# A change to a kernel

A Trainium2 kernel in raw Bass. Each change is traced through the code before it is run; then its result is given, and at the end why.

## The inputs

The reference program's inputs, by name, type and shape:

~~~text
x: float32 [12500, 16]
src: int32 [412500]
dst: int32 [412500]
edge_attr_8: float32 [412500, 8]
edge_weight1: float32 [412500, 1]
L0_gnn_edge_w: float32 [3, 8, 256]
L0_gnn_edge_b: float32 [3, 256]
L0_gnn_root_w: float32 [3, 16, 16]
L0_gnn_root_b: float32 [3, 16]
L0_gnn_bn_gamma: float32 [2, 16]
L0_gnn_bn_beta: float32 [2, 16]
L0_gnn_pred_w: float32 [16, 16]
L0_gnn_pred_b: float32 [16]
L1_gnn_W: float32 [16, 16]
L1_gnn_b: float32 [16]
~~~

## The kernel

This version passes the check below. Parts that the changes do not touch are left out, as marked.

~~~python
# ... lines 1 to 3 stand in the diff
from contextlib import ExitStack
F32, BF16, F16, I32 = mybir.dt.float32, mybir.dt.bfloat16, mybir.dt.float16, mybir.dt.int32
F32R = mybir.dt.float32r
ALU = mybir.AluOpType
ACT = mybir.ActivationFunctionType
AX = mybir.AxisListType
P = 128
N, D, EF, E, LAYERS = 12500, 16, 8, 412500, 3
FB = EF + 1
ROW = FB * D
ZONES = 4
NEAR = 25
NB = ZONES * NEAR
LANES = N // NB
DIGITS = P - LANES
NPAD = NB * P
T = 26
CHUNKS = 124
STREAM = T * CHUNKS
EPAD = P * STREAM
SLOTS = 2
GB = 5
# ... lines 26 to 37 stand in the diff
BANKS = 4
HEAD = 4
ROW_SLOTS = 5
W0, W1, W2 = 104, 64, 62
KEY_LOADS = 3
LOOK = 2 * GB
LOOKS = NB // LOOK
FOUND = GB * W2
PE_EDGES = TP_KEYS * P
FAR = 2.0 ** 90
BIG = 1.5e38
# ... lines 49 to 56 stand in the diff
        self.sem, self.n = sem, 0
def build(nc, io):
    ctx = ExitStack()
    def sb(name, shape, dt=F32):
        return ctx.enter_context(nc.sbuf_tensor(name, shape, dt))
    def sem(name):
        return Count(ctx.enter_context(nc.semaphore(name)))
    def slots(make, name, *a):
        return [make(f"{name}{s}", *a) for s in range(SLOTS)]
    with ctx:
        conv_table = nc.dram_tensor("conv_table", (NPAD, ROW), F32, kind="Internal").ap()
        max_table = nc.dram_tensor("max_table", (NPAD, D), F32, kind="Internal").ap()
        scanned = nc.dram_tensor("scanned", (EPAD, D), F32, kind="Internal").ap()
        key_rows = nc.dram_tensor("key_rows", (1 + DIGITS, CHUNKS, PE_EDGES), F16, kind="Internal").ap()
        key_pairs = key_rows[0, :, :].rearrange("(i s) e -> i (s e)", s=SLOTS)
        digit_pairs = key_rows[1:1 + DIGITS, :, :].rearrange("k (i s) e -> k i (s e)", s=SLOTS)
        conv_rows = conv_table.rearrange("(p b) c -> p b c", p=P)
        scanned_rows = scanned.rearrange("(p t) c -> p (t c)", p=P)
        src = sb("src", [P, STREAM], I32)
        same = sb("same", [P, STREAM], BF16)
        same_first = sb("same_first", [P, CHUNKS])
        x = sb("x_res", [P, NB, D])
        h = sb("h", [P, NB, D])
        agg = sb("agg", [P, NB, D])
        root = sb("root", [P, NB, D])
        tmp = sb("tmp", [P, NB, D])
        ident = sb("ident", [P, P])
# ... lines 84 to 89 left out
        ends_i = sb("ends_i", [P, NB], I32)
        rank = sb("rank", [P, 3, NB])
        rank_i = sb("rank_i", [P, NB], I32)
        node_id = sb("node_id", [P, NB])
# ... lines 94 to 96 left out
        edge_w = sb("edge_w", [LOT, PAIR * ROW])
        stat = sb("stat", [P, NB])
        stat2 = sb("stat2", [P, NB])
# ... lines 100 to 105 left out
        head_hi = sb("head_hi", [P, NB])
        row_i = sb("row_i", [D, 3, P], I32)
        row_m = sb("row_m", [D, 6, P])
        state = sb("state", [P, D])
        state_row = sb("state_row", [D, P])
        carry_row = sb("carry_row", [D, P])
        carry = sb("carry", [P, D + 1])
        carry_hi = sb("carry_hi", [P, NB, D])
        idx = slots(sb, "idx", [P, T], I32)
        G = slots(sb, "gathered", [P, T, ROW])
# ... lines 116 to 122 stand in the diff
        run_pair = sb("run_pair", [P, SLOTS, T, D])
        run = [run_pair[:, s, :, :] for s in range(SLOTS)]
        parts = [sb(f"part{k}", [P, ZONES * NEAR, D], F32R) for k in range(2)]
        zone_lane = sb("zone_lane", [P, ZONES])
        hot_line = sb("hot_line", [P, 2])
        key_pair = sb("key_pair", [P, SLOTS, PE_EDGES], F16)
        keys = [key_pair[:, s, :] for s in range(SLOTS)]
        apart = slots(sb, "apart", [P, PE_EDGES], F16)
        hot_key = slots(sb, "hot_key", [P, ZONES, PE_EDGES], F32R)
        xe = slots(sb, "xe", [P, 2 * LOT])
        xeT = sb("xeT", [LOT, P])
        dst = G[1][:, :, :].rearrange("p t c -> p (t c)")[:, 0:STREAM].bitcast(I32)
        pe_src, pe_tmp = (t[0:CHUNKS, :, :].rearrange("p b d -> p (b d)")[:, 0:PE_EDGES].bitcast(I32)
                          for t in (agg, tmp))
        hs = slots(sb, "hs", [P, P])
        hT = slots(sb, "hT", [P, P])
        rows = slots(sb, "rows", [P, GB, ROW])
# ... lines 140 to 153 left out
        scan = [r[:, :, :].rearrange("p b c -> p (b c)")[:, 0:D * T].rearrange("p (d t) -> p d t", t=T) for r in rows]
        pT = [ctx.enter_context(nc.psum_tensor(f"pT{s}", [P, 512], F32)) for s in range(SLOTS)]
        pY = [ctx.enter_context(nc.psum_tensor(f"pY{s}", [P, 3, 512], F32)) for s in range(SLOTS)]
        pE = [pY[0][:, 0, 0:PAIR * ROW], pY[0][:, 1, 0:PAIR * ROW], pT[0][:, P:P + PAIR * ROW]]
        pA = pT[1]
        pG = [b[:, 0:NEAR * D] for b in (pY[0][:, 2, :], pY[1][:, 0, :], pY[1][:, 1, :], pY[1][:, 2, :])]
# ... lines 160 to 165 left out
        s_free = slots(sem, "s_free")
        s_idx = slots(sem, "s_idx")
        s_run = slots(sem, "s_run")
        s_scan = slots(sem, "s_scan")
        s_flags = slots(sem, "s_flags")
        s_runfree = sem("s_runfree")
        s_step = sem("s_step")
# ... lines 173 to 179 left out
        s_hs = slots(sem, "s_hs")
        s_tr = slots(sem, "s_tr")
        s_hT = slots(sem, "s_hT")
        s_mm = slots(sem, "s_mm")
        s_rows = slots(sem, "s_rows")
        s_keys = sem("s_keys")
        s_hotk = slots(sem, "s_hotk")
        s_gath = sem("s_gath")
        s_pick = sem("s_pick")
# ... lines 189 to 193 left out
        s_pe_factors = sem("s_pe_factors")
        s_multiplied = sem("s_multiplied")
# ... lines 196 to 205 left out
        def gate(eng, who, s, value):
            eng.wait_ge(s.sem, value)
            if who == "pool":
                eng.sem_inc(tick[who].sem, 1)
        def bump(s, n=1):
            s.n += n
            return s.n
        first_loads = [(row_first, io["row_first"]), (rows_two, io["pieces"]), (counting, io["counting"]),
                       (node_id, io["node_id"])]
        node_loads = [(x, io["x"]), (ident, io["ident"]), (conv_w, io["conv_w"][0]), (root, io["digit_rows"])]
        dst_loads = [(dst, io["dst"])]
        loads = [(pe_src, io["pe_src"]), (src, io["src"]), (lanes, io["lanes"]),
# ... lines 218 to 225 left out
        bump(s_in, 16 * len(loads))
        IN_ALL = s_in.n
        FIRST_ALL = bump(s_first, 16 * len(first_loads))
        NODE_ALL = bump(s_x, 16 * len(node_loads))
        DST_ALL = bump(s_dst, 16 * len(dst_loads))
        def step(e, ins):
            ins.then_inc(s_step.sem, 1)
            s_step.n += 1
            e.wait_ge(s_step.sem, s_step.n)
        def tt(e, out, a, b, op):
            return e.tensor_tensor(out, a, b, op)
        INIT_ALL = 2 + 5 * SLOTS
        def vector_start(e):
            for s in range(SLOTS):
# ... lines 240 to 242 left out
                e.memset(pe_attr[s][:, :, :], 1.0).then_inc(s_init.sem, 1)
                e.memset(xe[s][:, :], 0.0).then_inc(s_init.sem, 1)
# ... lines 245 to 252 left out
        def whole_parts(e, out, of, by, middle):
            step(e, e.tensor_scalar(out, of, by, middle, ALU.mult, ALU.add))
            step(e, e.tensor_scalar(out, out, ROUND, None, ALU.add))
            step(e, e.tensor_scalar(out, out, ROUND, None, ALU.subtract))
        def vector_same(e):
# ... lines 258 to 260 left out
            firsts = same[:, :].rearrange("p (c t) -> p c t", t=T)[:, :, 0]
            step(e, e.tensor_copy(same_first[:, :], firsts))
            e.memset(firsts, 0.0).then_inc(s_init.sem, 1)
        def vector_masks(e):
            e.wait_ge(s_in.sem, IN_ALL)
            first, last, prev_last, next_first = (edge_i[:, k:k + 1] for k in range(4))
            tt(e, edge_m[:, 0:1], first, prev_last, ALU.is_equal)
            tt(e, edge_m[:, 1:2], first, last, ALU.is_equal)
            step(e, tt(e, edge_m[:, 2:3], next_first, last, ALU.is_equal))
            step(e, tt(e, edge_m[:, 3:4], edge_m[:, 1:2], edge_m[:, 2:3], ALU.mult))
            step(e, e.tensor_scalar(edge_m[:, 4:5], edge_m[:, 3:4], -1.0, 1.0, ALU.mult, ALU.add))
            whole_parts(e, edge_m[:, 0:1], first, 1.0 / NB, 0.5 / NB - 0.5)
            step(e, e.scalar_tensor_tensor(edge_m[:, 1:2], edge_m[:, 0:1], -float(NB), first, ALU.mult, ALU.add))
            step(e, e.tensor_scalar(head_lo[:, :], lanes[:, :], edge_m[:, 0:1], edge_m[:, 4:5],
                                    ALU.is_equal, ALU.mult))
            step(e, e.tensor_scalar(head_hi[:, :], lanes[:, 0:NB], edge_m[:, 1:2], None, ALU.is_equal))
            rf, rpl, rpf = (row_i[:, k, :] for k in range(3))
            tt(e, row_m[:, 0, :], rf, rpl, ALU.is_equal)
            step(e, tt(e, row_m[:, 1, :], rpf, rpl, ALU.is_equal))
            step(e, tt(e, row_m[:, 2, :], row_m[:, 0, :], row_m[:, 1, :], ALU.mult))
            e.tensor_scalar(row_m[:, 3, :], row_m[:, 0, :], BIG, -BIG, ALU.mult, ALU.add)
            step(e, e.tensor_scalar(row_m[:, 4, :], row_m[:, 2, :], BIG, -BIG, ALU.mult, ALU.add))
            whole = pe_tmp.bitcast(F32)
            whole_parts(e, whole, pe_src, 1.0 / NEAR, 0.5 / NEAR - 0.5)
            e.tensor_copy(apart[0][0:CHUNKS, :], whole).then_inc(s_v.sem, 1)
            step(e, e.scalar_tensor_tensor(pe_src, whole, -float(NEAR), pe_src, ALU.mult, ALU.add))
            e.tensor_scalar(keys[1][0:CHUNKS, :], pe_src, float(ZONES * ZONES), None, ALU.is_ge).then_inc(s_v.sem, 1)
            step(e, e.tensor_scalar(pe_tmp, pe_src, ZONES - 1, None, ALU.bitwise_and))
            e.tensor_copy(apart[1][0:CHUNKS, :], pe_tmp).then_inc(s_v.sem, 1)
            step(e, e.tensor_scalar(pe_src, pe_src, 2, ZONES - 1, ALU.logical_shift_right, ALU.bitwise_and))
            e.tensor_copy(keys[0][0:CHUNKS, :], pe_src).then_inc(s_v.sem, 1)
        on("vector")(vector_start)
        def masks_and_keys():
            on("vector")(vector_masks)
            v = s_v.n
            bump(s_v, 1 + DIGITS)
            def sync_keys(e):
                for k, (n, half) in enumerate(((0, apart[0]), (3, keys[1]), (1, apart[1]), (2, keys[0]))):
                    e.wait_ge(s_v.sem, v + k + 1)
                    e.dma_start(key_rows[n, :, :], half[0:CHUNKS, :]).then_inc(s_keys.sem, 16)
                e.wait_ge(s_keys.sem, 16 * (1 + DIGITS))
# ... lines 302 to 313 left out
        credits("dve", "vector", [s_pick] * BANKS)
        s_pick.n = BANKS
        credits("dve", "vector", [s_multiplied] * 2)
        s_multiplied.n = 2
# ... lines 318 to 324 left out
        def spread(t):
            return t.unsqueeze(2).to_broadcast([P, NB, D])
        def norm_relu():
            a0 = s_a.n
            bump(s_a)
            bump(s_v)
            v0 = s_v.n
            def vec(e):
                step(e, e.tensor_reduce(stat[:, :], x[:, :, :], AX.X, ALU.add))
                step(e, e.tensor_scalar(stat[:, :], stat[:, :], 1.0 / D, None, ALU.mult))
                step(e, tt(e, h[:, :, :], x[:, :, :], spread(stat[:, :]), ALU.subtract))
                step(e, tt(e, tmp[:, :, :], h[:, :, :], h[:, :, :], ALU.mult))
                step(e, e.tensor_reduce(stat2[:, :], tmp[:, :, :], AX.X, ALU.add))
                e.tensor_scalar(stat2[:, :], stat2[:, :], 1.0 / D, LN_EPS, ALU.mult,
# ... lines 339 to 341 left out
                step(e, tt(e, tmp[:, :, :], h[:, :, :], spread(stat2[:, :]), ALU.mult))
# ... lines 343 to 349 left out
        def publish_h():
            bump(s_v)
            on("vector")(lambda e: e.memset(sink[:, :], 0.0).then_inc(s_v.sem, 1))
        def node_product(weights, width, evacuate, wait_weights=None, h_ready=None):
            v_ready = s_v.n if h_ready is None else h_ready
            b = {k: [c.n for c in cs] for k, cs in
                 dict(hs=s_hs, tr=s_tr, hT=s_hT, mm=s_mm, rows=s_rows).items()}
            per_bank = 512 // width if width * GB > 512 else GB
            pieces = [(k, min(per_bank, GB - k)) for k in range(0, GB, per_bank)]
            it = GROUPS // SLOTS
            def act_stage(e, i, s):
                hf = h[:, :, :].rearrange("p b d -> p (b d)")
                e.copy(hs[s][:, 0:GB * D], hf[:, bass.ds((i * SLOTS + s) * GB * D, GB * D)]
                       ).then_inc(s_hs[s].sem, 1)
            def act_pair(e, i, more):
                for s in range(SLOTS):
# ... lines 366 to 369 left out
                    e.copy(hT[s][:, :], pT[s][:, 0:P]).then_inc(s_hT[s].sem, 1)
            def act(e):
# ... lines 372 to 375 left out
                with e.Fori(0, it - 1) as i:
# ... lines 377 to 379 left out
            def pe_turn(e, i, s):
                gate(e, "pe", s_hs[s], i + (b["hs"][s] + 1))
                e.transpose(pT[s][:, 0:P], hs[s][:, :], ident[:, :]).then_inc(s_tr[s].sem, 1)
            def pe_pair(e, i, more):
                for s in range(SLOTS):
# ... lines 385 to 388 left out
                    for n, (k, m) in enumerate(pieces):
                        ins = e.matmul(pY[s][:, n, 0:m * width], hT[s][:, :],
                                       weights[:, k * width:(k + m) * width], start=True, stop=True)
                    ins.then_inc(s_mm[s].sem, 1)
            def pe(e):
                if wait_weights is not None:
# ... lines 395 to 397 left out
                with e.Fori(0, it - 1) as i:
# ... lines 399 to 402 left out
            for cs in (s_hs, s_tr, s_hT, s_mm, s_rows):
                for c in cs:
                    bump(c, it)
        def table_product(wait_weights, h_ready):
            def evacuate(pieces, it, b):
                stored = [sem(f"s_store{len(programs['sync'])}_{r}") for r in range(ROW_SLOTS)]
                flat = root[:, :, :].rearrange("p b d -> p (b d)")
                def vec(e):
                    for g in range(GROUPS):
# ... lines 412 to 415 left out
                        for n, (k, m) in enumerate(pieces):
                            ps = pY[s][:, n, 0:m * CW].rearrange("p (b c) -> p b c", c=CW)
                            e.tensor_copy(row_slots[r][:, k:k + m, :], ps[:, :, 0:ROW])
                            ins = e.tensor_copy(flat[:, g * (GB * D) + k * D:g * (GB * D) + (k + m) * D].rearrange(
                                "p (b d) -> p b d", d=D), ps[:, :, ROW:CW])
                        ins.then_inc(s_rows[s].sem, 1)
# ... lines 422 to 432 left out
                bump(s_tab)
            node_product(conv_w, CW, evacuate, wait_weights, h_ready)
        def residual_product(weights):
            def evacuate(pieces, it, b):
                (k, m), = pieces
                flat = x[:, :, :].rearrange("p b d -> p (b d)")
                def vec(e):
                    with e.Fori(0, it) as i:
                        for s in range(SLOTS):
                            gate(e, "dve", s_mm[s], i + b["mm"][s] + 1)
                            there = flat[:, bass.ds((i * SLOTS + s) * GB * D, GB * D)]
                            e.tensor_tensor(there, there, pY[s][:, 0, 0:GB * D], ALU.add).then_inc(s_rows[s].sem, 1)
                on("vector")(vec)
            node_product(weights, D, evacuate)
        def pool_gather(name, table, width, steps, iters, ready):
            got = slots(sem, f"s_got_{name}")
            b_idx = [c.n for c in s_idx]
# ... lines 450 to 459 stand in the diff
                            ).then_inc(got[s].sem, 16)
            on("gpsimd")(pool)
            for c in s_free + s_idx:
                bump(c, iters)
            return got
        def node_gather(name, indices, table, width, ready, vec_group):
            b_free = [c.n for c in s_free]
            iters = GROUPS // SLOTS
            def act(e):
                e.wait_ge(s_ends.sem, 1)
                with e.Fori(0, iters) as i:
                    for s in range(SLOTS):
                        gate(e, "act", s_free[s], i + b_free[s])
# ... lines 473 to 479 stand in the diff
                    vec_group(e, i, s, last and s == SLOTS - 1)
            def vec(e):
                with e.Fori(0, iters - 1) as i:
                    vec_pair(e, i, False)
                vec_pair(e, iters - 1, True)
            on("vector")(vec)
        def load_keys(e, keyed, n):
            flat = key_pair[:, :, :].rearrange("p s e -> p (s e)")
            wide = P - 16
            for a, b in ((0, wide), (wide, LANES)):
                e.dma_start(flat[a:b, :], key_pairs[bass.ds(n, 1), :].to_broadcast([b - a, SLOTS * PE_EDGES])
# ... lines 491 to 510 stand in the diff
            e.sem_inc(s_hotk[s].sem, 1)
        def first_keys(name):
            keyed = sem(f"s_keyed_{name}")
            b_hotk = [c.n for c in s_hotk]
            def load(n):
                def sp(e):
                    if b_hotk[0] + n:
                        for s in range(SLOTS):
                            e.wait_ge(s_hotk[s].sem, b_hotk[s] + n)
                    load_keys(e, keyed, n)
                on("sync")(sp)
            load(0)
            return keyed, lambda: load(1)
        def first_hots(keyed, tp):
            b_gath, b_abs = s_gath.n, s_abs.n
            def act(e):
# ... lines 527 to 540 stand in the diff
            b_gath, b_pick, b_xt, b_xeT, b_prod, b_abs = (
                c.n for c in (s_gath, s_pick, s_xt, s_xeT, s_prod, s_abs))
# ... lines 543 to 553 stand in the diff
            def sp_body(e, i, more_keys, more_attr):
                if more_attr:
                    gate(e, "sp", s_factors, i * SLOTS + (b_fac + SLOTS))
                    load_attr(e, i + 1)
                if more_keys:
                    for s in range(SLOTS):
                        gate(e, "sp", s_hotk[s], i + (b_hotk[s] + 2))
                    load_keys(e, keyed, i + 2)
                for s in range(SLOTS):
                    gate(e, "sp", s_run[s], i + b_run[s] + 1)
                e.dma_start(scanned_rows[:, bass.ds(i * (SLOTS * T * D), SLOTS * T * D)],
# ... lines 565 to 567 left out
            def sp(e):
                for s in range(SLOTS):
                    e.wait_ge(s_free[s].sem, b_free[s])
                load_attr(e, 0)
                with e.Fori(0, iters - 2) as i:
                    sp_body(e, i, True, True)
                sp_body(e, iters - 2, False, True)
                sp_body(e, iters - 1, False, False)
# ... lines 576 to 590 stand in the diff
                                       start=(z == 0 and k == 0), stop=(z == ZONES - 1 and k == 1))
                ins.then_inc(s_gath.sem, 1)
# ... lines 593 to 613 stand in the diff
                pe_turn(e, c1, 0)
# ... lines 615 to 621 stand in the diff
                    for j in range(2):
                        pe_step(e, c2, j)
                pe_turn(e, c1, 1)
                if c2 is not None:
                    for j in range(2, HEAD):
                        pe_step(e, c2, j)
                pe_product(e, c1, 1)
            rows_taken = [c.n for c in s_rows]
            def pe(e):
                e.wait_ge(s_v.sem, v_parts)
                for s in range(SLOTS):
                    e.wait_ge(s_rows[s].sem, rows_taken[s])
# ... lines 634 to 643 stand in the diff
                if is_max:
                    return
                gate(e, "act", s_xt, number(c) * 2 + (half + 1 + b_xt))
# ... lines 647 to 670 stand in the diff
            def act_body(e, c, c1, c3):
                act_turn(e, c1, 0)
                act_factors(e, c1)
# ... lines 674 to 721 stand in the diff
                    return marks[0]
                def need(k):
# ... lines 724 to 730 stand in the diff
                        if c2 is not None:
# ... lines 732 to 738 stand in the diff
                                                       same_first[:, bass.ds(n, 1)], msg[:, :, 0], by, join))
                def flat(t):
                    return t[:, :, :].rearrange("p d t -> p (d t)")
# ... lines 742 to 772 stand in the diff
                    next_picks(4)
# ... lines 774 to 780 stand in the diff
                next_picks(6)
                need(m_f)
                gate(e, "dve", s_flags[s], i + (b_flags[s] + 1))
                gate(e, "dve", s_run[s], i + b_run[s])
                e.tensor_tensor_scan(flat(scan[s]), flat(flags[s]), flat(msg), 0.0,
                                     ALU.add if is_max else ALU.mult,
                                     ALU.max if is_max else ALU.add).then_inc(s_scan[s].sem, 1)
# ... lines 788 to 818 stand in the diff
            for cc in s_run + [s_runfree] + s_hotk + s_scan + s_flags:
                bump(cc, iters)
            bump(s_abs, CHUNKS * ZONES * 2)
# ... lines 822 to 828 stand in the diff
                bump(s_prod, 2 * TILES * CHUNKS)
                bump(s_pe_factors, CHUNKS)
        def parts_of_h():
            v = bump(s_v)
            def vec(e):
                step(e, e.tensor_copy(parts[0][0:LANES, :, :], h[0:LANES, :, :]))
                step(e, tt(e, tmp[0:LANES, :, :], h[0:LANES, :, :], parts[0][0:LANES, :, :].bitcast(F32), ALU.subtract))
                e.tensor_copy(parts[1][0:LANES, :, :], tmp[0:LANES, :, :]).then_inc(s_v.sem, 1)
            on("vector")(vec)
            return v
        def hand_over_vec():
            v = bump(s_v)
            on("vector")(lambda e: e.memset(sink[:, :], 0.0).then_inc(s_v.sem, 1))
            return v
        def last_of(e, level, width, cols):
            r = rank[:, level, cols]
            step(e, e.tensor_scalar(r, r, -1.0, 0.0, ALU.add, ALU.max))
            if level:
                step(e, e.scalar_tensor_tensor(r, rank[:, level - 1, cols], float(width), r, ALU.mult, ALU.add))
        def compare(e, entries, nodes_of, out):
# ... lines 849 to 851 left out
            step(e, tt(e, hit, entries, nodes_of.unsqueeze(2).to_broadcast(shape), ALU.is_le))
# ... lines 853 to 855 left out
        def look_digits(e):
            step(e, e.tensor_scalar(rows_high, rows_two, 7, 7, ALU.logical_shift_right, ALU.logical_shift_left))
            step(e, e.tensor_scalar(rows_low, rows_two, P - 1, None, ALU.bitwise_and))
            for part, half in zip(digits, (rows_high, rows_low)):
                tt(e, part[:, 0:W1], half[:, 0:W1], half[:, W1:2 * W1], ALU.subtract)
            e.memset(digits[0][:, W1:W1 + 1], 0.0)
            step(e, e.memset(digits[1][:, W1:W1 + 1], 1.0))
            for g in range(LOOKS):
                ins = e.tensor_scalar(row_level[:, g:g + 1], row_first[:, 0:1], -float(g * LOOK), None, ALU.add)
            step(e, ins)
# ... lines 866 to 869 left out
        def look_product(e, g):
# ... lines 871 to 873 left out
            for b in range(LOOK):
                bank, at = look_banks[g % 2 * 2 + b // GB], b % GB
                for k, part in enumerate(digits):
                    ins = e.matmul(bank[:, at, :], ahead[g % 2][:, b * P:(b + 1) * P], part[:, :],
                                   start=(k == 0), stop=(k == 1))
            ins.then_inc(s_look.sem, 1)
# ... lines 880 to 902 left out
        def look_gathers():
            def pool(e):
                for b in range(NB):
# ... lines 906 to 911 left out
                    e.indirect_dma_start(
                        out=found[b // GB][:, b % GB, :], out_offset=None,
                        in_=io["dst"].rearrange("p (k w) -> (p k) w", w=W2),
                        in_offset=bass.IndirectOffsetOnAxis(ap=rank_i[:, b:b + 1], axis=0)
                    ).then_inc(s_found[b // GB].sem, 16)
            on("gpsimd")(pool)
        def look_ends(groups):
            def vec(e):
# ... lines 920 to 924 left out
                if groups[-1] == GROUPS - 1:
                    last_of(e, 2, W2, slice(0, NB))
                    e.tensor_copy(ends_i[:, :], rank[:, 2, :]).then_inc(s_ends.sem, 1)
            on("vector")(vec)
        def nodes(name, is_max, normed=False):
            run_last = run[(CHUNKS - 1) % SLOTS]
            run_v = s_run[(CHUNKS - 1) % SLOTS].n
            tab = s_tab.n
            p0, v0 = s_p.n, s_v.n
            bump(s_p, 3)
            bump(s_v, 3)
            def vec_carry(e):
                e.wait_ge(s_run[(CHUNKS - 1) % SLOTS].sem, run_v)
                e.tensor_copy(state[:, :], run_last[:, T - 1, :]).then_inc(s_v.sem, 1)
                e.wait_ge(s_p.sem, p0 + 1)
                step(e, e.memset(state_row[:, 0:1], -BIG if is_max else 0.0))
                if is_max:
                    step(e, tt(e, state_row[:, 1:P], pT[0][0:D, 0:P - 1], row_m[:, 0, 1:P], ALU.mult))
                    step(e, tt(e, state_row[:, 1:P], state_row[:, 1:P], row_m[:, 3, 1:P], ALU.add))
                    step(e, e.tensor_tensor_scan(carry_row[:, :], row_m[:, 4, :], state_row[:, :], -BIG,
                                                 ALU.add, ALU.max))
                else:
                    step(e, tt(e, state_row[:, 1:P], pT[0][0:D, 0:P - 1], row_m[:, 0, 1:P], ALU.mult))
                    step(e, e.tensor_tensor_scan(carry_row[:, :], row_m[:, 2, :], state_row[:, :], 0.0,
                                                 ALU.mult, ALU.add))
                e.memset(sink[:, :], 0.0).then_inc(s_v.sem, 1)
                e.wait_ge(s_p.sem, p0 + 2)
                step(e, e.tensor_copy(carry[:, 0:D], pT[1][:, 0:D]))
                e.tensor_tensor(carry_hi[:, :, :], head_hi[:, :].unsqueeze(2).to_broadcast([P, NB, D]),
                                carry[:, 0:D].unsqueeze(1).to_broadcast([P, NB, D]),
                                ALU.mult).then_inc(s_v.sem, 1)
            on("vector")(vec_carry)
            rows_b = [c.n for c in s_rows]
            def pe(e):
                e.wait_ge(s_v.sem, v0 + 1)
                e.transpose(pT[0][0:D, 0:P], state[:, :], ident[:, :]).then_inc(s_p.sem, 1)
                e.wait_ge(s_v.sem, v0 + 2)
                e.transpose(pT[1][:, 0:D], carry_row[:, :], ident[0:D, 0:D]).then_inc(s_p.sem, 1)
# ... lines 963 to 966 left out
                w = NB * D // 4
# ... lines 968 to 970 left out
                e.matmul(pY[0][:, 2, 0:NB], head_lo[:, :], head_hi[:, :], start=True, stop=True
                         ).then_inc(s_p.sem, 1)
            on("tensor")(pe)
            def vec_join(e):
                e.wait_ge(s_p.sem, p0 + 3)
                w = NB * D // 4
                if is_max:
                    tflat = tmp[:, :, :].rearrange("p b d -> p (b d)")
                    step(e, e.tensor_scalar(stat[:, :], pY[0][:, 2, 0:NB], BIG, -BIG, ALU.mult, ALU.add))
                    for k in range(4):
                        ins = e.tensor_copy(tflat[:, k * w:(k + 1) * w], pY[k // 2][:, k % 2, 0:w])
                    step(e, ins)
                    step(e, tt(e, tmp[:, :, :], tmp[:, :, :], spread(stat[:, :]), ALU.add))
                else:
                    flat = root[:, :, :].rearrange("p b d -> p (b d)")
                    for k in range(4):
                        ins = tt(e, flat[:, k * w:(k + 1) * w], flat[:, k * w:(k + 1) * w],
                                 pY[k // 2][:, k % 2, 0:w], ALU.add)
                    step(e, ins)
# ... lines 990 to 993 left out
            joined, by = (tmp, ALU.max) if is_max else (root, ALU.add)
            def group_of(t, i, s):
                flat = t[:, :, :].rearrange("p b d -> p (b d)")
                return flat[:, bass.ds((i * SLOTS + s) * GB * D, GB * D)].rearrange("p (b d) -> p b d", d=D)
            def chunk(e, i, s, last):
                tt(e, group_of(whole, i, s), G[s][:, 0:GB, 0:D], group_of(joined, i, s), by
# ... lines 1000 to 1058 left out
        for layer in range(LAYERS):
# ... lines 1060 to 1063 left out
            if layer == 0:
# ... lines 1065 to 1069 left out
                keyed, second_keys = first_keys("conv0")
# ... lines 1071 to 1084 left out
            keyed, second_keys = first_keys(f"after{layer}")
# ... lines 1086 to 1136 left out
def kernel(**inputs):
# ... lines 1138 to 1144 left out
    def diagonal(n, blocks, width, bias, deep=P):
# ... lines 1146 to 1152 left out
    first, last = dst[:, 0], dst[:, -1]
# ... lines 1154 to 1171 left out
    near = np.arange(NEAR)
# ... lines 1173 to 1208 left out
    got = _run(nc, [arrays], core_ids=[0]).results[0]["out"]
    return np.asarray(got).reshape(NPAD, D)[:N]
~~~

## The check

Each version is built for the chip and then run in the instruction-level simulator with its race detector on. The run must end, and the outputs must be finite and agree with the reference within bounds. A version can fail by a data race, a semaphore race, a deadlock, NaN or inf, wrong values, a read of memory that it has not written, or a refusal by the build. The simulator fills memory that was never written with NaN and refuses most reads of bytes that still belong to an earlier tile.

## Change 1, to the kernel above

~~~diff
--- before.py
+++ after.py
@@ -1,3 +1,4 @@
+import itertools
 import numpy as np
 import concourse.bass as bass
 from concourse import mybir
@@ -26,12 +27,12 @@
 GROUPS = NB // GB
 CW = ROW + D
 PER_BANK = 512 // CW
-TP_CONV, TP_MAX = 11, 12
-TP_KEYS = max(TP_CONV, TP_MAX)
-TH = -(-TP_CONV // 2)
-LOTS = ((0, TH), (TH, TP_CONV))
+TP_CONV, TP_MAX = ((11, 11), (11, 12)), ((12, 12), (12, 12))
+TP_KEYS = max(sum(TP_CONV + TP_MAX, ()))
+TH = 6
+LOTS = {tp: ((0, TH), (TH, tp)) for tp in sum(TP_CONV, ())}
 PAIR = 2
-PIECES = [[(k, min(PAIR, b - a - k)) for k in range(0, b - a, PAIR)] for a, b in LOTS]
+PIECES = {tp: [[(k, min(PAIR, b - a - k)) for k in range(0, b - a, PAIR)] for a, b in lots] for tp, lots in LOTS.items()}
 TILES = 3
 DEEP = PAIR * D
 LOT = TILES * DEEP
@@ -49,8 +50,8 @@
 ROUND = 1.5 * 2.0 ** 23
 LN_EPS = BN_EPS = 1e-5
 assert EPAD >= E and E > (P - 1) * STREAM and GROUPS * GB == NB and GROUPS % SLOTS == 0
-assert CHUNKS % SLOTS == 0 and CHUNKS <= P and LANES * NB == N and DIGITS == 3 and NEAR <= 2 * ZONES * ZONES
-assert all(len(p) == TILES for p in PIECES) and TH == PAIR * TILES and LOT + PAIR * ROW <= 512 and TP_MAX * D <= 2 * LOT and TP_CONV >= HEAD + 7 and PE_EDGES <= NB * D
+assert CHUNKS % (2 * SLOTS) == 0 and CHUNKS <= P and LANES * NB == N and DIGITS == 3 and NEAR <= 2 * ZONES * ZONES
+assert all(len(p) == TILES for lots in PIECES.values() for p in lots) and TH == PAIR * TILES and LOT + PAIR * ROW <= 512 and TP_KEYS * D <= 2 * LOT and min(sum(TP_CONV, ())) >= HEAD + 7 and PE_EDGES <= NB * D
 assert W0 * W1 * W2 == EPAD and LOOKS * LOOK == NB and W0 <= P and GB * (W1 + 1) <= 512
 class Count:
     def __init__(self, sem):
@@ -116,7 +117,7 @@
         attr_pair = sb("attr_pair", [P, SLOTS * T * EF])
         attr = [attr_pair[:, s * T * EF:(s + 1) * T * EF].rearrange("p (t f) -> p t f", f=EF) for s in range(SLOTS)]
         attr1 = [attr_pair[:, s * T:(s + 1) * T] for s in range(SLOTS)]
-        pe_attr = slots(sb, "pe_attr", [P, TP_CONV, FB])
+        pe_attr = slots(sb, "pe_attr", [P, TP_KEYS, FB])
         msg_flat = sb("msg", [P, 448])
         msg = msg_flat[:, 0:D * T].rearrange("p (d t) -> p d t", t=T)
         flags = slots(sb, "flags", [P, D, T], BF16)
@@ -450,10 +451,10 @@
             def pool(e):
                 for c, v in ready:
                     e.wait_ge(c.sem, v)
-                with e.Fori(0, iters) as i:
-                    for s in range(SLOTS):
-                        gate(e, "pool", s_idx[s], i + (b_idx[s] + 1))
-                        for t in range(steps):
+                with e.Fori(0, iters // len(steps)) as k:
+                    for q, s in itertools.product(range(len(steps)), range(SLOTS)):
+                        gate(e, "pool", s_idx[s], k * len(steps) + (q + b_idx[s] + 1))
+                        for t in range(steps[q][s]):
                             e.indirect_dma_start(
                                 out=G[s][:, t, 0:width], out_offset=None, in_=table[:, :],
                                 in_offset=bass.IndirectOffsetOnAxis(ap=idx[s][:, t:t + 1], axis=0)
@@ -473,7 +474,7 @@
                         e.copy(idx[s][:, 0:GB], indices[:, bass.ds((i * SLOTS + s) * GB, GB)]
                                ).then_inc(s_idx[s].sem, 1)
             on("scalar")(act)
-            got = pool_gather(name, table, width, GB, iters, ready)
+            got = pool_gather(name, table, width, [[GB] * SLOTS], iters, ready)
             def vec_pair(e, i, last):
                 for s in range(SLOTS):
                     gate(e, "dve", got[s], (i + 1) * (16 * GB))
@@ -491,20 +492,21 @@
                             ).then_inc(keyed.sem, 16)
             e.dma_start(flat[LANES:P, :], digit_pairs[:, bass.ds(n, 1), :].rearrange("k i c -> k (i c)")
                         ).then_inc(keyed.sem, 16)
-        def hot_zones(e, n, s, zones, b_abs, tp):
+        def hot_zones(e, n, s, zones, b_abs, tp, between=lambda: None):
             at = n * (2 * ZONES) + (b_abs + zones[0] * 2)
             cols = slice((TP_KEYS - tp) * P, PE_EDGES)
             gate(e, "act", s_abs, at)
             for k, z in enumerate(zones):
                 e.activation(apart[k][:, cols], keys[s][:, cols], ACT.Abs, bias=zone_lane[:, z:z + 1]
                              ).then_inc(s_abs.sem, 1)
+            between()
             gate(e, "act", s_abs, at + 2)
             for k, z in enumerate(zones):
                 e.activation(hot_key[s][:, z, cols], apart[k][:, cols], ACT.Relu, bias=hot_line[:, 1:2],
                              scale=hot_line[:, 0:1]).then_inc(s_abs.sem, 1)
-        def hots_begin(e, keyed, i, s, b_abs, tp):
+        def hots_begin(e, keyed, i, s, b_abs, tp, between=lambda: None):
             gate(e, "act", keyed, i * (16 * KEY_LOADS) + 16 * KEY_LOADS)
-            hot_zones(e, i * SLOTS + s, s, (0, 1), b_abs, tp)
+            hot_zones(e, i * SLOTS + s, s, (0, 1), b_abs, tp, between)
         def hots_end(e, i, s, b_abs, tp):
             hot_zones(e, i * SLOTS + s, s, (2, 3), b_abs, tp)
             gate(e, "act", s_abs, (i * SLOTS + s) * (2 * ZONES) + (b_abs + 2 * ZONES))
@@ -527,14 +529,15 @@
                 if b_gath:
                     e.wait_ge(s_gath.sem, b_gath)
                 for s in range(SLOTS):
-                    hots_begin(e, keyed, 0, s, b_abs, tp)
-                    hots_end(e, 0, s, b_abs, tp)
+                    hots_begin(e, keyed, 0, s, b_abs, tp[0][s])
+                    hots_end(e, 0, s, b_abs, tp[0][s])
             on("scalar")(act)
         def edges(name, table, width, attr_dram, attr_width, ready, is_max, v_parts, keyed):
             tp = TP_MAX if is_max else TP_CONV
-            tg = T - tp
+            tg = [[T - k for k in pair] for pair in tp]
             iters = CHUNKS // SLOTS
-            first, last = (0, 0), (iters - 1, 1)
+            rounds = iters // 2
+            first, last = (0, 0, 0), (rounds - 1, 1, 1)
             b_free, b_run, b_hotk = ([c.n for c in cs] for cs in (s_free, s_run, s_hotk))
             b_rf = s_runfree.n
             b_scan, b_flags = ([c.n for c in cs] for cs in (s_scan, s_flags))
@@ -543,11 +546,20 @@
             b_fac, b_pefac, b_mul = s_factors.n, s_pe_factors.n, s_multiplied.n
             loaded = sem(f"s_attr_{name}")
             stored = sem(f"s_stored_{name}")
-            def after(c):
-                i, s = c
-                return (i, 1) if s == 0 else (i + 1, 0)
+            def turn(c):
+                return c[0] * 2 + c[1]
+            def later(c):
+                k, q, s = c
+                return (k, 1, s) if q == 0 else (k + 1, 0, s)
             def number(c):
-                return c[0] * SLOTS + c[1]
+                return turn(c) * SLOTS + c[2]
+            def near_of(c):
+                return tg[c[1]][c[2]]
+            def far_of(c):
+                return tp[c[1]][c[2]]
+            def picked(c):
+                k, q, s = c
+                return k * sum(sum(tp, ())) + sum(sum(tp[0:q], ())) + sum(tp[q][0:s])
             pair = SLOTS * T * attr_width
             def load_attr(e, i):
                 e.dma_start(attr_pair[:, 0:pair], attr_dram[:, bass.ds(i * pair, pair)]).then_inc(loaded.sem, 16)
@@ -576,15 +588,16 @@
                 e.sem_inc(s_tab.sem, 1)
             on("sync")(sp)
             bump(s_tab)
-            def since_bank(j):
+            def since_bank(c, j):
                 if j >= BANKS:
                     return BANKS
-                return tp + j - max(k for k in range(tp) if k % BANKS == j)
+                before = tp[c[1]][0] if c[2] else tp[1 - c[1]][1]
+                return before + j - max(k for k in range(before) if k % BANKS == j)
             def pe_step(e, c, j):
-                i, s = c
+                s = c[2]
                 bank = j % BANKS
-                at = (TP_KEYS - tp + j) * P
-                gate(e, "pe", s_pick, number(c) * tp + (b_pick + j - since_bank(j) + 1))
+                at = (TP_KEYS - far_of(c) + j) * P
+                gate(e, "pe", s_pick, picked(c) + (b_pick + j - since_bank(c, j) + 1))
                 for z in range(ZONES):
                     for k, part in enumerate(parts):
                         ins = e.matmul(pG[bank], hot_key[s][:, z, at:at + P], part[:, z * NEAR:(z + 1) * NEAR, :],
@@ -593,21 +606,21 @@
             def pe_turn(e, c, half):
                 if is_max:
                     return
-                a, b = LOTS[half]
-                gate(e, "pe", s_pick, number(c) * tp + (b + b_pick))
+                a, b = LOTS[far_of(c)][half]
+                gate(e, "pe", s_pick, picked(c) + (b + b_pick))
                 gate(e, "pe", s_multiplied, number(c) * 2 + (half + b_mul))
-                e.transpose(pT[0][0:LOT, 0:P], xe[c[1]][:, half * LOT:(half + 1) * LOT], ident[:, :]
+                e.transpose(pT[0][0:LOT, 0:P], xe[c[2]][:, half * LOT:(half + 1) * LOT], ident[:, :]
                             ).then_inc(s_xt.sem, 1)
             def pe_product(e, c, half):
                 if is_max:
                     return
                 gate(e, "pe", s_xeT, number(c) * 2 + (half + 1 + b_xeT))
-                for q, (k, m) in enumerate(PIECES[half]):
+                for q, (k, m) in enumerate(PIECES[far_of(c)][half]):
                     rows_of = slice(q * DEEP, (q + 1) * DEEP)
                     e.matmul(pE[q][:, 0:m * ROW], xeT[rows_of, :], edge_w[rows_of, 0:m * ROW],
                              start=True, stop=True).then_inc(s_prod.sem, 1)
             def pe_hots(e, c):
-                gate(e, "pe", s_hotk[c[1]], c[0] + (b_hotk[c[1]] + 1))
+                gate(e, "pe", s_hotk[c[2]], turn(c) + (b_hotk[c[2]] + 1))
             def pe_body(e, c1, c2):
                 for j in range(HEAD, HEAD + 5):
                     pe_step(e, c1, j)
@@ -615,7 +628,7 @@
                 for j in range(HEAD + 5, HEAD + 7):
                     pe_step(e, c1, j)
                 pe_product(e, c1, 0)
-                for j in range(HEAD + 7, tp):
+                for j in range(HEAD + 7, far_of(c1)):
                     pe_step(e, c1, j)
                 if c2 is not None:
                     pe_hots(e, c2)
@@ -634,10 +647,14 @@
                 pe_hots(e, first)
                 for j in range(HEAD):
                     pe_step(e, first, j)
-                pe_body(e, first, (0, 1))
-                with e.Fori(0, iters - 1) as i:
-                    pe_body(e, (i, 1), (i + 1, 0))
-                    pe_body(e, (i + 1, 0), (i + 1, 1))
+                pe_body(e, first, (0, 0, 1))
+                with e.Fori(0, rounds - 1) as k:
+                    for q in range(2):
+                        a, b = (k, q, 1), later((k, q, 0))
+                        pe_body(e, a, b)
+                        pe_body(e, b, later(a))
+                pe_body(e, (rounds - 1, 0, 1), (rounds - 1, 1, 0))
+                pe_body(e, (rounds - 1, 1, 0), last)
                 pe_body(e, last, None)
             on("tensor")(pe)
             def act_turn(e, c, half):
@@ -647,24 +664,24 @@
                 gate(e, "act", s_prod, number(c) * (2 * TILES) + (TILES * half + b_prod))
                 e.copy(xeT[:, :], pT[0][0:LOT, 0:P]).then_inc(s_xeT.sem, 1)
             def act_factors(e, c):
-                i, s = c
+                i, s = turn(c), c[2]
                 gate(e, "act", loaded, i * 16 + 16)
                 if is_max:
                     gate(e, "act", s_multiplied, number(c) + b_mul)
                     e.copy(pA[:, 0:T], attr1[s]).then_inc(s_factors.sem, 1)
                 else:
                     gate(e, "act", s_multiplied, number(c) * 2 + (b_mul - 1))
-                    e.copy(pe_attr[s][:, :, 0:EF], attr[s][:, tg:T, :]).then_inc(s_pe_factors.sem, 1)
+                    e.copy(pe_attr[s][:, 0:far_of(c), 0:EF], attr[s][:, near_of(c):T, :]).then_inc(s_pe_factors.sem, 1)
                     gate(e, "act", s_multiplied, number(c) * 2 + b_mul)
-                    e.copy(pA[:, 0:tg * EF], attr[s][:, 0:tg, :].rearrange("p t f -> p (t f)")
+                    e.copy(pA[:, 0:near_of(c) * EF], attr[s][:, 0:near_of(c), :].rearrange("p t f -> p (t f)")
                            ).then_inc(s_factors.sem, 1)
             def act_flags(e, c):
-                i, s = c
+                i, s = turn(c), c[2]
                 gate(e, "act", s_scan[s], i + b_scan[s])
                 e.copy(flags[s][:, :, :], same[:, bass.ds(number(c) * T, T)].unsqueeze(1).to_broadcast([P, D, T])
                        ).then_inc(s_flags[s].sem, 1)
             def act_store(e, c):
-                i, s = c
+                i, s = turn(c), c[2]
                 gate(e, "act", s_scan[s], i + (b_scan[s] + 1))
                 gate(e, "act", s_runfree, i + b_rf)
                 e.copy(run[s][:, :, :], scan[s][:, :, :].rearrange("p d t -> p t d")).then_inc(s_run[s].sem, 1)
@@ -674,48 +691,53 @@
                 act_flags(e, c1)
                 if c is not None:
                     act_store(e, c)
-                if c3 is not None:
-                    gate(e, "act", s_gath, number(c1) * tp + (tp + b_gath))
-                    hots_begin(e, keyed, *c3, b_abs, tp)
-                act_turn(e, c1, 1)
-                if c3 is not None:
-                    hots_end(e, *c3, b_abs, tp)
+                if c3 is None:
+                    act_turn(e, c1, 1)
+                else:
+                    gate(e, "act", s_gath, picked(c1) + (far_of(c1) + b_gath))
+                    hots_begin(e, keyed, turn(c3), c3[2], b_abs, far_of(c3),
+                               lambda: act_turn(e, c1, 1))
+                    hots_end(e, turn(c3), c3[2], b_abs, far_of(c3))
             def act(e):
                 e.wait_ge(s_init.sem, INIT_ALL + is_max)
-                act_body(e, None, (0, 0), (1, 0))
-                act_body(e, (0, 0), (0, 1), (1, 1))
-                with e.Fori(1, iters - 1) as i:
-                    act_body(e, (i - 1, 1), (i, 0), (i + 1, 0))
-                    act_body(e, (i, 0), (i, 1), (i + 1, 1))
-                act_body(e, (iters - 2, 1), (iters - 1, 0), None)
-                act_body(e, (iters - 1, 0), last, None)
+                act_body(e, None, (0, 0, 0), (0, 1, 0))
+                act_body(e, (0, 0, 0), (0, 0, 1), (0, 1, 1))
+                with e.Fori(0, rounds - 1) as k:
+                    for q in range(2):
+                        a = later((k, q, 0))
+                        b = later((k, q, 1))
+                        act_body(e, (k, q, 1), a, later(a))
+                        act_body(e, a, b, later(b))
+                act_body(e, (rounds - 1, 0, 1), (rounds - 1, 1, 0), None)
+                act_body(e, (rounds - 1, 1, 0), last, None)
                 act_store(e, last)
             on("scalar")(act)
             def pick(e, c, j):
-                i, s = c
-                gate(e, "dve", s_gath, number(c) * tp + (b_gath + j + 1))
+                s = c[2]
+                gate(e, "dve", s_gath, picked(c) + (b_gath + j + 1))
                 at = j * D
                 e.tensor_reduce(xe[s][:, at:at + D], pG[j % BANKS].rearrange("p (r d) -> p d r", d=D),
                                 AX.X, ALU.max).then_inc(s_pick.sem, 1)
             MARKS = 3 if is_max else 4
             base = [0]
             def lot_product(e, c, half):
-                i, s = c
+                s = c[2]
                 if half == 0:
                     gate(e, "dve", s_pe_factors, number(c) + (b_pefac + 1))
                 gate(e, "dve", s_prod, number(c) * (2 * TILES) + (TILES * half + TILES + b_prod))
                 g4 = G[s][:, :, :].rearrange("p t (d f) -> p t d f", f=FB)
-                for q, (k, m) in enumerate(PIECES[half]):
-                    at = LOTS[half][0] + k
-                    ins = tt(e, g4[:, tg + at:tg + at + m, :, :],
+                for q, (k, m) in enumerate(PIECES[far_of(c)][half]):
+                    at = LOTS[far_of(c)][half][0] + k
+                    ins = tt(e, g4[:, near_of(c) + at:near_of(c) + at + m, :, :],
                              pE[q][:, 0:m * ROW].rearrange("p (t d f) -> p t d f", d=D, f=FB),
                              pe_attr[s][:, at:at + m, :].unsqueeze(2).to_broadcast([P, m, D, FB]), ALU.mult)
                 ins.then_inc(s_multiplied.sem, 1)
             def body(e, c, c1, c2, got):
-                i, s = c
+                i, s = turn(c), c[2]
                 n = number(c)
                 marks = [0]
                 g = G[s]
+                near, far = near_of(c), far_of(c)
                 def mark(ins):
                     ins.then_inc(s_step.sem, 1)
                     marks[0] += 1
@@ -724,7 +746,7 @@
                     gate(e, "dve", s_step, n * MARKS + (base[0] + k))
                 def next_picks(*js):
                     for j in js:
-                        if c1 is not None and j < tp:
+                        if c1 is not None and j < far_of(c1):
                             pick(e, c1, j)
                 def head_picks(*js):
                     for j in js:
@@ -732,7 +754,7 @@
                             pick(e, c2, j)
                 def pool_columns_read():
                     if c2 is not None:
-                        indices(e, (i + 1, s))
+                        indices(e, later(c))
                 def first_row():
                     by, join = (ALU.add, ALU.max) if is_max else (ALU.mult, ALU.add)
                     return mark(e.scalar_tensor_tensor(msg[:, :, 0], scan[1 - s][:, :, T - 1],
@@ -742,31 +764,31 @@
                 def rows_of(a, b):
                     return msg[:, :, a:b].rearrange("p d t -> p t d")
                 gate(e, "dve", s_factors, n + (b_fac + 1))
-                gate(e, "dve", got[s], i * (16 * tg) + 16 * tg)
+                gate(e, "dve", got[s], c[0] * (16 * (tg[0][s] + tg[1][s])) + 16 * sum(tg[q][s] for q in range(c[1] + 1)))
                 if is_max:
                     by = pA[:, 0:T].unsqueeze(2).to_broadcast([P, T, D])
-                    m_g = mark(tt(e, rows_of(0, tg), g[:, 0:tg, 0:D], by[:, 0:tg, :], ALU.mult))
+                    m_g = mark(tt(e, rows_of(0, near), g[:, 0:near, 0:D], by[:, 0:near, :], ALU.mult))
                     next_picks(2)
                     need(m_g)
                     pool_columns_read()
                     next_picks(3, 4)
-                    gate(e, "dve", s_pick, n * tp + (tp + b_pick))
-                    m_p = mark(tt(e, rows_of(tg, T), xe[s][:, 0:tp * D].rearrange("p (t d) -> p t d", d=D),
-                                  by[:, tg:T, :], ALU.mult))
+                    gate(e, "dve", s_pick, picked(c) + (far + b_pick))
+                    m_p = mark(tt(e, rows_of(near, T), xe[s][:, 0:far * D].rearrange("p (t d) -> p t d", d=D),
+                                  by[:, near:T, :], ALU.mult))
                     next_picks(5)
                     need(m_p)
                     e.sem_inc(s_multiplied.sem, 1)
                 else:
                     g4 = g[:, :, :].rearrange("p t (d f) -> p t d f", f=FB)
-                    factors = pA[:, 0:tg * EF].rearrange("p (t f) -> p t f", f=EF)
+                    factors = pA[:, 0:near * EF].rearrange("p (t f) -> p t f", f=EF)
                     def total(a, b):
                         return mark(e.tensor_reduce(
                             rows_of(a, b), g[:, a:b, :].rearrange("p t (d f) -> p t d f", f=FB), AX.X, ALU.add))
-                    m_g = mark(tt(e, g4[:, 0:tg, :, 0:EF], g4[:, 0:tg, :, 0:EF],
-                                  factors.unsqueeze(2).to_broadcast([P, tg, D, EF]), ALU.mult))
+                    m_g = mark(tt(e, g4[:, 0:near, :, 0:EF], g4[:, 0:near, :, 0:EF],
+                                  factors.unsqueeze(2).to_broadcast([P, near, D, EF]), ALU.mult))
                     next_picks(2)
                     need(m_g)
-                    m_tg = total(0, tg)
+                    m_tg = total(0, near)
                     next_picks(3)
                     need(m_tg)
                     pool_columns_read()
@@ -774,7 +796,7 @@
                     lot_product(e, c, 1)
                     next_picks(5)
                     gate(e, "dve", s_multiplied, n * 2 + (b_mul + 2))
-                    m_tp = total(tg, T)
+                    m_tp = total(near, T)
                     need(m_tp)
                 e.sem_inc(s_free[s].sem, 1)
                 m_f = first_row()
@@ -788,31 +810,36 @@
                 next_picks(7, 8, 9)
                 if not is_max and c1 is not None:
                     lot_product(e, c1, 0)
-                next_picks(*range(10, tp))
+                next_picks(*range(10, TP_KEYS))
                 head_picks(0, 1)
                 gate(e, "dve", s_scan[s], i + (b_scan[s] + 1))
                 assert marks[0] == MARKS
             got = pool_gather(name, table, width, tg, iters, ready)
             def indices(e, c):
-                i, s = c
-                return e.tensor_scalar(idx[s][:, 0:tg], src[:, bass.ds(number(c) * T, tg)],
+                s = c[2]
+                return e.tensor_scalar(idx[s][:, 0:near_of(c)], src[:, bass.ds(number(c) * T, near_of(c))],
                                        0.0, None, ALU.add).then_inc(s_idx[s].sem, 1)
             def vec(e):
                 for s in range(SLOTS):
                     e.wait_ge(s_free[s].sem, b_free[s])
-                indices(e, (0, 0))
-                indices(e, (0, 1))
-                for j in range(tp):
-                    pick(e, (0, 0), j)
+                indices(e, first)
+                indices(e, (0, 0, 1))
+                for j in range(far_of(first)):
+                    pick(e, first, j)
                     if j == 9 and not is_max:
                         lot_product(e, first, 0)
                 for j in range(2):
-                    pick(e, (0, 1), j)
+                    pick(e, (0, 0, 1), j)
                 base[0] = s_step.n
-                with e.Fori(0, iters - 1) as i:
-                    body(e, (i, 0), (i, 1), (i + 1, 0), got)
-                    body(e, (i, 1), (i + 1, 0), (i + 1, 1), got)
-                body(e, (iters - 1, 0), last, None, got)
+                with e.Fori(0, rounds - 1) as k:
+                    for q in range(2):
+                        a, b = (k, q, 0), (k, q, 1)
+                        body(e, a, b, later(a), got)
+                        body(e, b, later(a), later(b), got)
+                for a, b in (((rounds - 1, 0, 0), (rounds - 1, 0, 1)),):
+                    body(e, a, b, later(a), got)
+                    body(e, b, later(a), later(b), got)
+                body(e, (rounds - 1, 1, 0), last, None, got)
                 body(e, last, None, None, got)
                 s_step.n += MARKS * CHUNKS
             on("vector")(vec)
@@ -822,7 +849,7 @@
             bump(s_factors, CHUNKS)
             bump(s_multiplied, CHUNKS if is_max else 2 * CHUNKS)
             for cc in (s_gath, s_pick):
-                bump(cc, CHUNKS * tp)
+                bump(cc, rounds * sum(sum(tp, ())))
             if not is_max:
                 for cc in (s_xt, s_xeT):
                     bump(cc, 2 * CHUNKS)
~~~

### Trace

1. The diff, hunk by hunk.
- Import of `itertools`.
- `TP_CONV`, `TP_MAX` become per (turn parity q, slot s): conv ((11,11),(11,12)), max all 12. `TP_KEYS` = 12. `LOTS` and `PIECES` are keyed by 11 and 12.
- Asserts reworded; `pe_attr` grows from 11 to 12 entries.
- `pool_gather` takes a table of steps; `node_gather` passes `[[GB] * SLOTS]`.
- `hot_zones`/`hots_begin` get `between`; `first_hots` uses `tp[0][s]`.
- `edges`: chunk becomes (k, q, s), with `turn`, `later`, `near_of`, `far_of`, `picked`; `since_bank(c, j)`.
- The PE, ACT and DVE loops run over 31 rounds of four chunks; the gates on `s_pick`, `s_gath` and `got` are recounted.
- `act_turn(c1, 1)` moves between the Abs pair and the first Relu pair.
- `indices` writes `near_of(c)` columns; the final bump is `rounds * sum(sum(tp, ()))`.

2. Build constants. 124 % 4 = 0. For 12, the lots are (0,6),(6,12), each cut into three pieces of 2. For 11, the second lot is (6,11), cut 2,2,1, so every entry has three tiles. `TP_KEYS * D` = 192 = 2*96. min 11 >= HEAD + 7 = 11. All asserts hold. `pe_attr` adds 36 bytes in each of two tensors; the total cannot be formed from the printed lines.

3. Pick counts. A conv round has 11+11+11+12 = 45 picks. `picked` gives (k,0,0)=45k, (k,0,1)=45k+11, (k,1,0)=45k+22, (k,1,1)=45k+33, and the next round starts at 45k+45. The bump is 31*45 = 1395, equal to the picks issued.

4. Is `since_bank` right across chunk lengths? For (k,1,1), `before` = tp[1][0] = 11; bank 0 was last used at k=8, distance 3; bank 3 at k=7, distance 7. For (k+1,0,0), `before` = tp[1][1] = 12, distance 4 in all banks. The first chunk of a call also uses 12, and every call ends on a 12 chunk. At the first conv, `b_pick` = 4, so j=0 asks for 1 and j=3 for 4, which the credits meet. Each matmul group therefore waits for the pick of its own bank.

5. Can the moved `act_turn` deadlock? ACT in `act_body(c, c1, c3)` now waits `s_xt` for half 1 of c1 before Relu of zones 0 and 1. PE reaches that transpose after `pe_hots(c2)`, with c2 = c1+1. That chunk's hot keys came from the preceding `act_body`, or from `first_hots`. PE also needs `s_pick` = picked(c1)+far(c1), met by the DVE's `next_picks(*range(10, TP_KEYS))`, whose filter `j < far_of(c1)` admits 11 only for a 12 chunk. Those picks need `lot_product(c1, 0)`, fed by `act_turn(c1, 0)` and `act_factors(c1)`, both earlier on ACT. No cycle. The Relu still follows `gate(e, "act", s_abs, at + 2)`, and `apart` is not touched by `act_turn`.

6. Key columns: an 11 chunk writes hot keys from column 128 and PE reads `(12 - 11 + j) * P`; a 12 chunk starts at 0. Both use the chunk's own `far_of`, `c3` included. In `xe[1]`, columns 176:192 hold old finite picks, or the zero from `memset`, during an 11 chunk. `pE[q][:, 0:m * ROW]` with m=1 takes only the first block of `edge_w`; the lines that fill it are left out, but 11-edge conv already had this form.

7. `got` counts. For slot 1 the gathers are 15 at q=0 and 14 at q=1. The DVE waits 464k + 240 at (k,0,1) and 464k + 464 at (k,1,1). The pool issues `range(steps[q][s])`, the same 15 and 14, gated by `s_idx[s]` at 2k+q+b+1. The count is exact, and the next batch on a slot starts only after the DVE has passed the wait for the last. No semaphore race here.

8. Which columns of G may the next gather write, and when? In the conv body of c, once `need(m_tg)` has closed `total(0, near)`, `pool_columns_read()` calls `indices(e, later(c))`, which increments `s_idx[s]`. That frees columns 0:near_of(c) only. The other columns, near:T, are still live: `lot_product(e, c, 1)` writes the upper part, then `m_tp = total(near, T)` reads all of them. The old kernel used one `tg` = 15 for conv, so the next gather wrote 0:15 and the rest of the chunk used 15:26, which are disjoint.

9. The new lengths by hand, slot 1.
- c = (0,0,1): near 15, far 11. Next (0,1,1) gathers 0:14 while 15:26 is live. Disjoint.
- c = (0,1,1): near 14, far 12. `later(c)` = (1,0,1), near 15. The pool gathers t = 0..14 into `G[1][:, t, 0:width]`, with t=14 among them, while `total(14, 26)` has yet to read column 14.
Column 14 holds the product of the first PE edge of chunk (0,1,1), written by `lot_product(c, 0)` in the previous body. Slot 0 always has near 15 and is clean.

10. Is something else ordering t=14 behind `total(14, T)`? The pool's only gates are `ready` before the loop and `gate(e, "pool", s_idx[s], ...)`. `s_free[s]` is incremented only after `need(m_tp)`, and this gather never waits on it. `s_idx[1]` is incremented by `indices`, ahead of `lot_product(e, c, 1)` and `total` in DVE order. The fourteen gathers in front of t=14 give time but no order; the Trainium skill's page on DMA says the completion semaphore is the ordering an author has. The DVE's next wait on `got[1]` is in the next body of that slot, too late to protect this read. So the DMA write of G[1] column 14 and the Vector read of it are unordered.

11. Frequency: the first case is in round 0 of the first conv, at the (0,1,1) to (1,0,1) step. It repeats in each of the first 30 rounds; the last has no later chunk. In max all near values are 14 and the far part lies in `xe`, so max is clean.

12. The rest. `pe_attr[s][:, 0:far_of(c), 0:EF]` against `attr[s][:, near_of(c):T, :]` has matching sizes 11 or 12, and `memset` to 1.0 covers the whole tile. The PE loop, the peeled chunks and the ACT loops visit all 124 chunks once: 1 + 4*30 + 3 for PE, 2 + 120 + 2 for ACT. DVE does 120 + 4.

13. Weighing. Counts, banks and the moved turn hold. The one fault is the 14-to-15 step in slot 1, present on every schedule as a missing order. Timing probably leaves the value intact, since t=14 comes last. The forecast is a data race on G[1] column 14 between the pool's gather and `total(near, T)`.

Verdict before the run: it fails with a data race (chance of passing: 8 in 100).

### Result

The version failed with a data race.

~~~text
RaceCondition: Single-core race (core 0)
WRITE(gathered1) without proper synchronization with prior op READ(gathered1) which is DVE instruction #404, but this WRITE is only synchronized with DVE instructions through #398. The current op is SDMA packets on SWDGE queue 0 (qPoolDynamic) engines 0,1,2,3,4,5,6,7,8,9,10,11,12,13,14,15 (#188 on engine 0).
Prior Instruction I-4879 : DVE TensorReduce wait:S[s_multiplied]>=R[DVE_tmp_4876] out=[dt.float32@msg_set+14:[[448, 128], [1, 12], [26, 16]]] in=[dt.float32@gathered1_set+2016:[[3744, 128], [9, 192], [1, 9]]] op=AluOpType.add axis=AxisListType.X  update:S[s_step]++1
Current Instruction I-946 :  PL DMACopy out=[dt.float32@gathered1_set+2016:[[3744, 128], [1, 144]]] in=[dt.float32@conv_table_set:[[144, 12800], [1, 144]], dt.int32@idx1_set+14:[[26, 128], [1, 1]], R[Pool_last_index_944]] queue=qPoolDynamic mode=Copy oob_is_err=True cce_op=AluOpType.bypass single_packet=False ant_dge_precooked=False  update:S[s_got_conv01]+=16
~~~

## Trying a fix

Steps 9 and 10 found this: offset 2016 is 14 * 144, column 14, where I-946 writes while I-4879 (#404) reads, ordered only through #398. Column 14 must wait for `s_free[1]`; gating only the gather beyond the previous length leaves the other fourteen early. Slot 0 and max are constant.

~~~diff
--- before.py
+++ after.py
@@ -449,4 +449,5 @@
             got = slots(sem, f"s_got_{name}")
             b_idx = [c.n for c in s_idx]
+            b_done = [c.n for c in s_free]
             def pool(e):
                 for c, v in ready:
@@ -456,4 +457,6 @@
                         gate(e, "pool", s_idx[s], k * len(steps) + (q + b_idx[s] + 1))
                         for t in range(steps[q][s]):
+                            if t == steps[q - 1][s]:
+                                gate(e, "pool", s_free[s], k * len(steps) + (q + b_done[s]))
                             e.indirect_dma_start(
                                 out=G[s][:, t, 0:width], out_offset=None, in_=table[:, :],
~~~

Before column 14 of (k,0,1) the pool waits for base + 2k, the increment after `need(m_tp)` of (k-1,1,1); at k = 0 the base is already met. That body needs only gathers issued earlier, so no cycle arises. Later `s_free` increments follow the counted ones on the Vector engine. The `got` counts stay. A further fault hidden behind the first race is the main risk, with the left-out `tick` lines a smaller one. Chance of passing: 85 in 100.

The patched version passed the check.

The run confirms that the added wait closes the race, and no second fault shows; the patched version was not run on a chip. It cures the fault: at k = 0 the wait is already met, and later it orders only the fifteenth gather behind the far total. That gather's overlap with the second lot product and the far total is given up. The forecast's doubt about `tick` rested on left-out lines.

## Why change 1 failed

An access is ordered against another engine's only by a wait, or a chain of waits, that covers it; the rule comes from the message and the code. Before the change a single `tg`, 15 in a convolution, kept the columns released early apart from those still to be read.

The chip has no other order either: the pool and vector engines synchronise only through semaphores, so a gather that lands early would corrupt the sum (not run). The fourteen gathers in front do not forbid it.

The trace in hindsight. The forecast was right, by the real cause, and steps 8 to 10 decided it.

Recounted: 45 picks a round and 31 * 45 = 1395; 16 * 29 = 464; bank distances 3 and 7; 30 unsafe handovers per convolution.

Step 6 leaned on left-out lines for `edge_w`. The patched version leaves the pick counts, the banks and the moved `act_turn` as the change wrote them, and its pass bears them and the use of `edge_w` out as far as the check goes. Step 13's guess that the values probably stay intact remains not run.

To carry over. When a fixed split of a shared buffer becomes a split that varies by chunk, compare the columns that the current chunk's early release lets the next chunk write with the columns the current chunk has still to read or write, for each successive pair on the slot, the wrap to the next round included, and order any overlap by a wait.
